# A change to a kernel

A Trainium2 kernel in raw Bass. Each change is traced through the code before it is run; then its result is given, and at the end why.

## The inputs

The reference program's inputs, by name, type and shape:

~~~text
L0_attn_hidden_states: float32 [4, 512, 512]
L0_attn_Wq: float32 [512, 2048]
L0_attn_Wk: float32 [512, 2048]
L0_attn_Wv: float32 [512, 2048]
L0_attn_Wo: float32 [2048, 512]
L0_attn_bo: float32 [512]
L0_ffn_gate_w: float32 [8, 512]
L0_ffn_gate_proj_w: float32 [8, 256, 512]
L0_ffn_up_proj_w: float32 [8, 256, 512]
L0_ffn_down_proj_w: float32 [8, 512, 256]
L0_c: float32 [4, 512]
L0_wmod: float32 [512, 3072]
L1_attn_W_in: float32 [1024, 512]
L1_attn_W_out: float32 [512, 1024]
L1_attn_A_theta: float32 [2, 512, 16]
L1_attn_B_real: float32 [2, 512, 16]
L1_attn_B_imag: float32 [2, 512, 16]
L1_attn_C_real: float32 [2, 512, 16]
L1_attn_C_imag: float32 [2, 512, 16]
L1_attn_norm_w: float32 [512]
L1_ffn_w_gate: float32 [512, 2048]
L1_ffn_w_up: float32 [512, 2048]
L1_ffn_w_down: float32 [2048, 512]
L1_c: float32 [4, 512]
L1_wmod: float32 [512, 3072]
~~~

## The kernel

This version passes the check below. Parts that the changes do not touch are left out, as marked.

~~~python
import math
from contextlib import ExitStack
import concourse.bass as bass
from concourse import mybir
F32 = mybir.dt.float32
F32R = mybir.dt.float32r
BF16 = mybir.dt.bfloat16
I32 = mybir.dt.int32
U32 = mybir.dt.uint32
ALU = mybir.AluOpType
ACT = mybir.ActivationFunctionType
AX_X = mybir.AxisListType.X
P = 128
NB = 4
S = 512
H = 512
NT = S // P
NC = H // P
GA = 8
GE = 8
GD = 4
HD = 64
VW = 2 * HD + 2
DS = 16
EPS = 1e-5
EPS_RMS = float(2.0 ** -23)
MAGIC = 1597463007.0
HI, LO = 0, 1
R_GA0, R_GB0, R_G1, R_R1, R_GB1, R_SB0, R_CB0 = range(7)
N_ROWS = 7
SA, CA, GAT, SB, CB, GBT = range(6)
COL_KIND = {(0, SA): 0, (0, CA): 1, (1, SA): 0, (1, CA): 1, (1, SB): 2, (1, CB): 3}
ROW_KIND = {(0, SB): R_SB0, (0, CB): R_CB0, (0, GAT): R_GA0, (0, GBT): R_GB0, (1, GAT): R_R1, (1, GBT): R_GB1}
MOD_PARTS = [(0, GAT), (0, SB), (0, CB), (0, GBT), (1, GAT), (1, SA), (1, CA), (1, SB), (1, CB), (1, GBT)]
# ... lines 35 to 41 stand in the diff
X0_AT, X0_COUNT = (0, 1, 0, 0), (16, 16, 32, 48)
ROW_LOADS = {"A": -32 * (GA - 1), "D": 32}
CAP = NB * S
MT = P
SLOTS = (2 * NB * S + GE * (MT - 1)) // MT
HS_ROWS = GE * CAP + NB * S
ZERO_ROWS = HS_ROWS // (4 * (GA - 2))
TAB_ROW, TAB_W, TAB_BUF, TAB_END, TAB_FIRST = range(5)
TABW = 40
HP = H + 4
NY = 4
NS = 8
SPARE = NY * P
ZW = ZERO_ROWS // P * HP // 8
# ... lines 56 to 89 left out
ROUTES = [("rt", 0), ("pf", 0)]
# ... lines 91 to 93 left out
def plan_ring():
    at, n = {("ln", 0, 0, 0): 0, ("ln", 0, 0, 1): 2}, 4
    size = {"tail": NT, "ln": NC // 2, "mod": 1, "rt": 1, "pf": 1, "res": NT}
    for stage, groups in (("A", GA), ("B", 0), ("C", 1), ("D", GD)):
        for part in FRONT + BACK if stage == "B" else []:
            at[part] = n
            n += size[part[0]]
        for g in range(groups):
            for b in range(NB):
                tail, ln = tail_of(stage, g, b), layernorms(stage, g, b)
                parts = [("tail", *tail)] if tail else []
                if ln:
                    halves = [("ln", *ln, 0), ("ln", *ln, 1)]
                    parts = halves[:1] + parts + halves[1:]
# ... lines 108 to 114 stand in the diff
                if (stage, g, b) == LAST_A:
                    parts = ROUTES + parts
                for part in parts:
                    at[part] = n
                    n += size[part[0]]
    at[("tail", "D", GD - 1, 3)] = n
    return at
RING = plan_ring()
def ln_end(k, b):
    return RING[("ln", k, b, 1)] + NC // 2
def ring_at(stage, g, b):
    if isinstance(g, int):
        return RING[("tail", stage, g, b)]
# ... lines 128 to 155 left out
def build(nc, x_in, wa, wbe, wdn, winout, coef, cT, wmod0, wmod1, gwT, bo, norm_w, out, rows_d_):
# ... lines 157 to 160 left out
    with ExitStack() as ctx:
        def sb(name, shape, dt=F32):
            return ctx.enter_context(nc.sbuf_tensor(name, shape, dt))
        def sem(name):
            return ctx.enter_context(nc.semaphore(name))
# ... lines 166 to 171 left out
        ident = sb("ident", [P, P])
# ... lines 173 to 176 left out
        gcol = sb("gcol", [P, NC, NB])
# ... lines 178 to 201 left out
                    a("pps", [P, 2, 256]), a("at", [P, 2, 2, 2, MT], F32R),
                    a("mst", [P, 8, 1024]), a("tab", [1, 5, TABW], I32), a("sm", [P, NS, 4]))
        (hT, hF, (hg, hts, sgs, pps, at, mst, tab, sm)) = shared(
            [lambda a: a("hT", [P, 2, NC, NB * S], F32R), lambda a: a("hF", [P, NC, NB * S]), over_hT])
        hold1 = sb("hold1", [P, 16384])
        def weights(a):
            return a("W1a", [P, 4096], F32R), a("W2", [P, 4096], F32R), a("w2_pad", [P, 16]), a("W1b", [P, 4096], F32R)
        def over_w2(a):
            return a("before_xw", [P, 4096]), a("xw", [P, NT, H])
        def over_mods(a):
            return a("before_mw", [P, 4096]), a("mw", [P, NC * H]), a("prow", [NB, 4, H])
        def over_x0(a):
            return a("before_x0", [P, 4096]), a("x0", [P, 2, NT, H])
# ... lines 215 to 221 stand in the diff
        def over_pro(a):
            return a("before_wm", [P, 2064]), a("wm", [P, 2, NC * H])
        def over_a(a):
            return (a("kt", [P, 2, 2, 256], F32R), a("vt", [P, 2, 2, 2, VW], F32R), a("qt", [P, 2, 2, S], F32R),
                    a("ot", [P, 2, 2, S], F32R), a("kvb", [P, 2, 2, P], F32R), a("rr", [P, 2, S]),
                    a("bor", [P, H]), a("colrow", [NB, H]))
        def over_ot(a):
            return a("before_num", [P, 5136]), a("num", [P, 2, S])
        def over_front(a):
            return a("h2", [P, 2, NT, HP])
        def over_slots(a):
            return a("before_yt", [P, 4128]), a("yt", [P, NY, H]), a("gbt", [P, NY, H])
        def over_c(a):
# ... lines 235 to 252 left out
        def scratch(at_, *shape):
# ... lines 254 to 257 left out
            elif len(shape) == 3:
# ... lines 259 to 302 left out
        row_stored = [sem(f"mod_row_stored{i}") for i in range(N_ROWS)]
        const_ready = sem("constants_ready")
        routing_consts = sem("routing_masks_ready")
        aconst = sem("stage_a_constants")
        pchain = sem("prologue_chain")
        stage_full = [sem(f"stage_full{i}") for i in range(2)]
        split_hi = sem("split_hi")
        split_done = sem("split_done")
        row_full = [sem(f"row_full{i}") for i in range(2)]
        crow_full = sem("crow_full")
        ring_full = sem("ring_full")
        ring_read = sem("ring_read")
        ring_done = sem("ring_done")
        ln_chain = sem("ln_chain")
# ... lines 317 to 324 stand in the diff
        pj_lo = sem("a_proj_lo")
        kvmm = sem("a_kv_accumulated")
        kvb_hi = sem("a_kvb_hi")
        kvb_lo = sem("a_kvb_lo")
        nn_full = sem("a_norm_num_full")
        n_out = sem("a_num_copied")
        x0_loaded = [sem(f"x_loaded_again{i}") for i in range(2)]
        acc_begun = sem("a_last_sum_begun")
        r_rec = sem("a_norm_inverted")
        o_num = sem("a_out_normalised")
        o_hi = sem("a_out_hi")
        o_lo = sem("a_out_lo")
        sum_done = sem("a_sum_completed")
        zero_ready = sem("zero_row_ready")
# ... lines 339 to 391 left out
        def _(sp):
# ... lines 393 to 413 left out
            def we_store(g, j):
                x = j % 2
                sp.wait_ge(split_done, split_e_at(g, j) + 1)
                for half in (HI, LO):
                    if j < 3:
                        sp.dma_start(ws_d[bass.ds(g - 1, 1), half, 2 * j:2 * j + 2, :, :].rearrange("a c p n -> p (a c) n"),
                                     esp[:, x, half, :].rearrange("p (c n) -> p c n", c=2).bitcast(F32)) \
                            .then_inc(e_stored[x], 16)
                    else:
                        sp.dma_start(ws_d[GE - 2:GE, half, bass.ds(g - 1, 1), :, :].rearrange("e a p n -> p (e a) n"),
                                     esp[:, x, half, :].rearrange("p (e n) -> p e n", e=2).bitcast(F32)) \
# ... lines 425 to 445 left out
            def load_expert(e):
# ... lines 447 to 449 left out
                elif e == 1:
# ... lines 451 to 480 left out
            def step_a(g, b):
# ... lines 482 to 496 left out
                if last:
# ... lines 498 to 500 left out
                    if b == 1:
                        mrow_load(0)
                        sp.wait_ge(row_stored[R_G1], 16)
                        for b_ in range(NB):
                            sp.dma_start(gcol[:, :, b_], rows_d[R_G1, b_, :].rearrange("(c p) -> p c", p=P),
# ... lines 506 to 587 left out
        def _(pe):
            def mm3(o, lhs, rhs, start, stop, **kw):
                pe.matmul(o, lhs(HI), rhs(HI), start=start, stop=False, **kw)
                pe.matmul(o, lhs(HI), rhs(LO), start=False, stop=False, **kw)
                return pe.matmul(o, lhs(LO), rhs(HI), start=False, stop=stop, **kw)
            def hcol(c, b, t):
                return lambda s: hT[:, s, c, b * S + t * P:b * S + (t + 1) * P]
# ... lines 595 to 603 left out
            def ln_transposes(ln, half):
                if ln is None:
                    return
                k, b = ln
                if half == 0:
                    pe.wait_ge(xn_ready, ln_index(k, b) + 1)
                for i in range(2):
                    n, c = RING[("ln", k, b, half)] + i, 2 * half + i
                    o = ring_slot(n, n % 2)
                    for t in range(NT):
                        last = pe.transpose(o[:, t * P:(t + 1) * P], xn_of(k, b)[:, t, c * P:(c + 1) * P], ident[:, :])
                    last.then_inc(ring_full, 1)
# ... lines 616 to 628 left out
            def prefix(b):
# ... lines 630 to 632 left out
                pe.matmul(o[:, 0:(NT + 1) * 8], upper[:, :], pmask.rearrange("p t e -> p (t e)"), start=True, stop=False,
                          skip_group_check=True)
                for t in range(NT):
                    last = pe.matmul(o[:, (t + 1) * 8:(NT + 1) * 8], ones[:, :],
                                     pmask[:, t:t + 1, :].to_broadcast([P, NT - t, 8]), start=False, stop=t == NT - 1,
                                     skip_group_check=True)
# ... lines 639 to 644 left out
            def mod_columns(o, r):
                for m in range(NC):
                    last = pe.transpose(o[:, m * NB:(m + 1) * NB], r[:, m * P:(m + 1) * P], ident[0:NB, 0:NB])
# ... lines 648 to 658 left out
            def warm_up(count):
                for _ in range(count):
                    pe.transpose(bank[4][:, 0:P], ident[:, :], ident[:, :])
            def pro():
# ... lines 663 to 671 left out
                ln_transposes((0, 0), 0)
                ln_transposes((0, 0), 1)
            def tail_a(g, b, n0):
# ... lines 675 to 678 left out
                for t in range(NT):
                    o = ring_slot(n0 + t, par_of("A", g, b, t))
                    for c in range(2):
                        last = mm3(o[:, :], lambda h, c=c: ot[:, h, c, t * P:(t + 1) * P],
# ... lines 683 to 690 left out
            def step_a(g, b):
# ... lines 692 to 701 left out
                def accumulate(t):
# ... lines 703 to 705 left out
                    for pair in range(2):
                        last = mm3(bank[4][:, pair * VW:(pair + 1) * VW],
                                   lambda h: kt[:, t % 2, h, pair * P:(pair + 1) * P],
                                   lambda h: vt[:, t % 2, h, pair, :],
                                   t == 0 and pair == 0, t == NT - 1, skip_group_check=True)
                    last.then_inc(kvmm, 1)
                for t in range(NT):
                    if not (first and b == 0 and t < 2):
                        pe.wait_ge(pj_lo, s * 6 + (t - 1))
                    for c in range(NC):
                        last = mm3(bank[t % 2][:, :], hcol(c, b, t), lambda h, c=c: wkv[:, h, c, :],
# ... lines 717 to 726 left out
                for pair in range(2):
                    pe.wait_ge(pj_lo, s * 6 + (3 + pair))
                    for c in range(NC):
                        last = mm3(bank[pair][:, :], lambda h, c=c: wq[:, h, c, pair * P:(pair + 1) * P],
# ... lines 731 to 734 left out
                    if first:
                        ln_transposes(ln, pair)
                if routing:
                    prefix(0)
                if not first:
                    ln_transposes(ln, 0)
                mod_products(g, b, 2)
                tails("A", g, b)
                if not first:
                    ln_transposes(ln, 1)
                pe.wait_ge(pj_lo, s * 6 + 6)
                pe.wait_ge(kvb_lo, s + 1)
                for pair in range(2):
                    if pair == 1 and not (first and b == 0):
                        pe.wait_ge(n_out, s * 2)
                    for i, (wl, wr) in enumerate(((HI, HI), (HI, LO), (LO, HI))):
# ... lines 751 to 755 left out
            def front():
                router(1)
                tail_a(GA - 1, 3, RING[("tail", *LAST_A)])
                ln_transposes((1, 2), 0)
                ln_transposes((1, 2), 1)
                prefix(1)
                router(2)
                ln_transposes((1, 3), 0)
                ln_transposes((1, 3), 1)
# ... lines 765 to 768 left out
            def rows_transpose(i):
# ... lines 770 to 772 left out
                for c in range(NC):
                    last = pe.transpose(bank[4][:, c * MT:(c + 1) * MT], hg[:, i % 3, 3 + c * P:3 + (c + 1) * P], ident[:, :])
                last.then_inc(th_full, 1)
            def gate_up(i):
# ... lines 777 to 785 left out
                for c in range(NC):
                    last = mm3(bank[i % 2][:, :], lambda s, c=c: hts[:, i % 2, s, c, :], lambda s, c=c: w(s, c),
# ... lines 788 to 793 left out
            def act_transpose(i):
# ... lines 795 to 797 left out
                for k in range(2):
                    last = pe.transpose(bank[5][:, k * MT:(k + 1) * MT], pps[:, i % 2, k * P:(k + 1) * P], ident[:, :])
                last.then_inc(ta_full, 1)
            def down(i):
# ... lines 802 to 806 left out
                for k in range(2):
                    last = mm3(bank[6 + i % 2][:, :], lambda s, k=k: at[:, i % 2, s, k, :], lambda s, k=k: w(s, k),
# ... lines 809 to 815 left out
                for i in range(SLOTS):
                    gate_up(i)
                    if i >= 1:
                        down(i - 1)
                act_transpose(SLOTS - 1)
                down(SLOTS - 1)
            def back():
                pe.wait_ge(m_scaled, 8)
                for half, banks in ((0, (0, 1)), (1, (4, 5))):
                    if half == 0:
                        pe.wait_ge(s_p, SLOTS)
                    for ic in range(8):
                        for j in range(2):
# ... lines 829 to 846 stand in the diff
                if b == 0:
                    pe.wait_ge(m_lo, 4)
                    pe.wait_ge(y_evac, SLOTS)
                for t in range(NT):
                    n = NT * b + t
                    if n >= 6:
                        pe.wait_ge(y_read, n - 5)
                    for c in range(NC):
                        last = mm3(bank[YB[n % 6]][:, :], hcol(c, b, t), lambda h, c=c: M[:, h, c, :],
                                   c == 0, c == NC - 1)
                    last.then_inc(y_full, 1)
                gated_h(b)
                for half in range(2):
                    ln_transposes(C_LNS[b], half)
            def tail_d(g, b, n0):
# ... lines 862 to 865 left out
                for t in range(NT):
                    o = ring_slot(n0 + t, par_of("D", g, b, t))
                    for r in range(4):
                        last = mm3(o[:, :], lambda h, r=r: ad[:, r, h, t * P:(t + 1) * P],
                                   lambda h, r=r: wdd[:, h, r, :], r == 0, r == 3)
                    last.then_inc(ring_full, 1)
            def step_d(g, b):
                s = g * NB + b
                first = isinstance(g, int) and g == 0
                if first:
                    need_h(3, b)
                for r in range(4):
                    if first and b == 0 and r < 2:
                        pe.wait_ge(y_read, (NT * NB - 4, NT * NB)[r])
                    if b == 0:
                        pe.wait_ge(split_done, split_d_at(g, r) + 1)
                    if not (first and b == 0 and r < 2):
                        pe.wait_ge(d_h, s * 4 + (r - 1))
                    for u, o, full in ((0, bank[r % 2], dg_full), (1, bank[4 + r % 2], du_full)):
                        for c in range(NC):
# ... lines 886 to 894 stand in the diff
            walk(pe, pro, step_a, front, slots, back, step_c, step_d, epi)
        @block.scalar
        def _(act):
            def load_row(stage_, g, b):
                kind = {"A": R_GA0, "D": R_GB1}[stage_]
                if b == 0 and isinstance(g, int) and g == (GA - 1 if stage_ == "A" else 0):
                    act.wait_ge(row_stored[kind], 16)
                if stage_ == "A":
                    if b >= 2:
                        act.wait_ge(ring_read, RING[("tail", "A", GA - 1, b - 2)] + NT)
                elif isinstance(g, int) and g == 0 and b < 2:
                    act.wait_ge(ring_read, RING[("tail", "A", GA - 1, b + 2)] + NT)
                elif b >= 2:
                    act.wait_ge(ring_read, ring_at(stage_, g, b - 2) + NT)
                elif isinstance(g, int):
# ... lines 910 to 914 left out
            def wsplit(count, j, dst):
                act.wait_ge(stage_full[j % 2], count)
                act.activation(dst, stage[:, j % 2, :], ACT.Copy).then_inc(split_hi, 1)
# ... lines 918 to 923 left out
            def split_e(g, j):
                wsplit((g - 1) * 64 + 16 * (j // 2 + 5), j, esp[:, j % 2, HI, :])
# ... lines 926 to 930 left out
            def ln_out(ln, half):
                if ln is None:
                    return
                k, b = ln
                n0 = RING[("ln", k, b, half)]
                if k == 0:
                    act.wait_ge(col_done, 2)
                elif k == 1:
                    act.wait_ge(ring_done, RING[("mod", 8, "col")] + 1)
                if n0 > 0:
                    act.wait_ge(ring_read, n0)
                for i in range(2):
                    n, c = n0 + i, 2 * half + i
                    act.wait_ge(ring_full, n + 1)
                    if n >= 2:
                        act.wait_ge(ring_done, n - 1)
                    if k == 1:
                        act.activation(hF[:, c, b * S:(b + 1) * S], TAIL[n % 2][:, :], ACT.Copy) \
                            .then_inc(ring_read, 1)
                        continue
                    act.activation(tmp[:, n % 2, :], TAIL[n % 2][:, :], ACT.Identity,
                                   scale=modc[:, k, 1, c, b:b + 1], bias=modc[:, k, 0, c, b:b + 1]) \
                        .then_inc(ring_read, 1)
                    act.wait_ge(ring_read, n + 1)
                    act.activation(hT[:, HI, c, b * S:(b + 1) * S], tmp[:, n % 2, :], ACT.Copy) \
                        .then_inc(h_hi, 1)
# ... lines 957 to 962 left out
            def pro():
# ... lines 964 to 968 left out
                ln_out((0, 0), 0)
                ln_out((0, 0), 1)
# ... lines 971 to 975 left out
            def out_hi(s, pair):
                act.wait_ge(o_num, s * 2 + (pair - 1))
                act.activation(ot[:, HI, pair, :], num[:, pair, :], ACT.Copy).then_inc(o_hi, 1)
            def num_out(s, pair):
# ... lines 980 to 983 left out
                act.activation(num[0:HD, pair, :], top[0:HD, :], ACT.Copy)
                act.activation(num[HD:P, pair, :], low[HD:P, :], ACT.Copy).then_inc(n_out, 1)
            def step_a(g, b):
# ... lines 987 to 992 left out
                for t in range(NT):
# ... lines 994 to 998 left out
                    act.activation(kt[:, t % 2, HI, :], bank[t % 2][:, 0:256], ACT.Relu)
                    act.activation(vt[:, t % 2, HI, :, 0:P],
                                   bank[t % 2][:, 256:512].rearrange("p (a n) -> p a n", a=2), ACT.Copy) \
# ... lines 1002 to 1023 left out
                for pair in range(2):
# ... lines 1025 to 1027 left out
                    act.activation(qt[:, HI, pair, :], bank[pair][:, :], ACT.Relu).then_inc(pj_hi, 1)
                    if first:
                        ln_out(ln, pair)
                if not first:
                    ln_out(ln, 0)
# ... lines 1033 to 1036 left out
                for lo in (0, HD):
                    q, other = slice(lo, lo + HD), slice(HD - lo, P - lo)
                    act.activation(kvb[q, HI, :, q], kv[q, :, q], ACT.Copy)
                    ins = act.activation(kvb[q, HI, :, other], kv[q, :, P:P + 1].to_broadcast([HD, 2, HD]), ACT.Copy)
                ins.then_inc(kvb_hi, 1)
                if not first:
                    ln_out(ln, 1)
# ... lines 1044 to 1049 left out
            def front():
# ... lines 1051 to 1054 left out
                ln_out((1, 2), 0)
                ln_out((1, 2), 1)
                router(2)
                ln_out((1, 3), 0)
                ln_out((1, 3), 1)
                router(3)
            def slots():
                def rows_hi(i):
# ... lines 1063 to 1065 left out
                    act.activation(hts[:, i % 2, HI, :, :], bank[4][:, :].rearrange("p (c n) -> p c n", c=NC), ACT.Copy) \
# ... lines 1067 to 1074 left out
                def act_hi(i):
# ... lines 1076 to 1078 left out
                    act.activation(at[:, i % 2, HI, :, :], bank[5][:, 0:2 * MT].rearrange("p (k n) -> p k n", k=2), ACT.Copy) \
# ... lines 1080 to 1093 left out
                for i in range(SLOTS):
# ... lines 1095 to 1097 left out
                        rows_hi(i + 1)
                    silu(i)
                    if i + 4 < SLOTS:
                        rows_load(i + 4)
                    if 16 <= i < 24:
                        if i == 16:
                            act.wait_ge(m_loaded, 16 * 8)
                        act.activation(mst[:, i - 16, 512:1024], mst[:, i - 16, 512:1024], ACT.Copy,
                                       scale=kcoef[:, i - 16:i - 15]).then_inc(m_scaled, 1)
                act_hi(SLOTS - 1)
            def back():
                act.wait_ge(dn_full, SLOTS)
                split_d(0, 0)
                split_d(0, 1)
# ... lines 1112 to 1127 stand in the diff
            def ln_scaled(k, b):
                p = (k - 2) * NB + b
                act.wait_ge(c_scaled, p + 1)
                if p >= 2:
                    act.wait_ge(ring_full, ln_end(2 + (p - 2) // NB, (p - 2) % NB))
                col = column((k, b))
                for t in range(NT):
                    last = act.activation(xn_of(k, b)[:, t, :], x[:, b * NT + t, :], ACT.Identity,
                                          scale=crs[:, col + t:col + t + 1], bias=cnm[:, col + t:col + t + 1])
                last.then_inc(xn_ready, 1)
            def squares(b):
                for t in range(NT):
                    n = NT * b + t
# ... lines 1141 to 1145 left out
            def step_c(b):
                if b > 0:
                    ln_scaled(*((2, 3), (3, 0), (3, 1))[b - 1])
                squares(b)
                if b == 0:
                    ln_scaled(2, 2)
# ... lines 1152 to 1155 left out
                if C_LNS[b]:
                    ln_out(C_LNS[b], 0)
                    ln_out(C_LNS[b], 1)
            def step_d(g, b):
# ... lines 1160 to 1162 left out
                def absolute(r):
                    act.wait_ge(d_h, s * 4 + (r + 1))
                    if r == 0:
                        if first and b == 0:
                            act.wait_ge(ring_full, ln_end(3, 3))
                        else:
                            act.wait_ge(d_sp, s * NSP)
                    act.activation(ab4[:, r, :], hh[:, r, :], ACT.Abs).then_inc(d_abs, 1)
                for r in range(4):
                    act.wait_ge(dg_full, s * 4 + (r + 1))
                    if first and b == 0 and r == 0:
                        act.wait_ge(y_full, NT * NB)
                    if not (first and b == 0):
                        act.wait_ge(d_lo, s * 4 + (r - 3))
                    act.activation(hh[:, r, :], bank[r % 2][:, :], ACT.Silu).then_inc(d_silu, 1)
# ... lines 1178 to 1193 stand in the diff
                    act.wait_ge(c_add, NT * NB)
                for r in range(4):
                    act.wait_ge(d_sp, s * NSP + (NSP - 3 + r))
                    act.activation(ad[:, r, HI, :], hh[:, r, :], ACT.Copy).then_inc(d_hi, 1)
                if b == 0:
                    split_d(g, 4)
                    split_d(g, 5)
            walk(act, pro, step_a, front, slots, back, step_c, step_d, lambda: None)
        @block.vector
        def _(dve):
            def link(ins, sem_, count):
                ins.then_inc(sem_, 1)
                dve.wait_ge(sem_, count)
# ... lines 1207 to 1220 left out
                    seq(dve.tensor_tensor(na[:, :], ve[:, :], rstd[:, :], ALU.mult), "ln")
# ... lines 1222 to 1238 left out
                seq(dve.tensor_scalar(ve[:, :], mv[:, :, 1], EPS, None, ALU.add), "ln")
                inv_sqrt()
            def ln_apply(k, b):
# ... lines 1242 to 1247 left out
                for t in range(NT):
                    last = dve.tensor_scalar(xn_of(k, b)[:, t, :], x[:, b * NT + t, :], mv[:, t, 0:1], rstd[:, t:t + 1],
                                             ALU.subtract, ALU.mult)
                last.then_inc(xn_ready, 1)
            def apply_rows(b):
# ... lines 1253 to 1261 left out
                for t in range(NT):
                    dve.scalar_tensor_tensor(out=xn_of(1, b)[:, t, :], in0=x[:, b * NT + t, :], scalar=mv[:, t, 0:1],
                                             in1=mrow[:, 0, :], op0=ALU.subtract, op1=ALU.mult).then_inc(ln_chain, 1)
# ... lines 1265 to 1287 left out
            def logits(b):
# ... lines 1289 to 1295 left out
                dve.tensor_tensor(lg[:, :, :], lg[:, :, :], m4[:, 0, :].unsqueeze(2).to_broadcast([P, NT, 8]),
                                  ALU.subtract).then_inc(rt_sub, 1)
# ... lines 1298 to 1332 left out
            def slot_table():
# ... lines 1334 to 1351 left out
                seq(tt(one(sv), one(si), one(sv), ALU.subtract), "rt")
# ... lines 1353 to 1360 left out
            def pro():
# ... lines 1362 to 1364 left out
                dve.memset(vt[:, :, HI, :, P:VW].bitcast(F32), 1.0)
                dve.memset(vt[:, :, LO, :, P:VW].bitcast(F32), 0.0).then_inc(aconst, 1)
# ... lines 1367 to 1379 left out
                for c in range(NC):
                    dve.wait_ge(h_hi, c + 1)
                    dve.tensor_tensor(hT[:, LO, c, 0:S], tmp[:, c % 2, :], hT[:, HI, c, 0:S].bitcast(F32),
                                      ALU.subtract).then_inc(ring_done, 1)
            def first_split(j):
# ... lines 1385 to 1387 left out
                dve.tensor_tensor(W1a[:, 2048 + j * 1024:3072 + j * 1024], stage[:, j, :],
                                  W1a[:, j * 1024:(j + 1) * 1024].bitcast(F32), ALU.subtract) \
                    .then_inc(split_done, 1)
            def tuple_coefficients():
# ... lines 1392 to 1396 left out
                seq(dve.tensor_tensor(cin[:, 1, :, :], cin[:, 1, :, :], cin[:, 2, :, :], ALU.subtract), "p")
# ... lines 1398 to 1449 left out
            def invert(s, pair, halves=(0, 1)):
                dve.wait_ge(n_out, s * 2 + (pair - 1))
                for half in halves:
                    h = slice(half * 256, (half + 1) * 256)
# ... lines 1454 to 1458 left out
            def out_lo(s, pair):
                dve.wait_ge(o_hi, s * 2 + (pair - 1))
                dve.tensor_tensor(ot[:, LO, pair, :], num[:, pair, :], ot[:, HI, pair, :].bitcast(F32),
                                  ALU.subtract).then_inc(o_lo, 1)
            def step_a(g, b):
# ... lines 1464 to 1467 left out
                for t in range(NT):
                    dve.wait_ge(pj_hi, s * 6 + (t + 1))
                    dve.scalar_tensor_tensor(out=kt[:, t % 2, LO, :], in0=bank[t % 2][:, 0:256], scalar=0.0,
                                             in1=kt[:, t % 2, HI, :].bitcast(F32), op0=ALU.max, op1=ALU.subtract)
                    dve.tensor_tensor(vt[:, t % 2, LO, :, 0:P],
                                      bank[t % 2][:, 256:512].rearrange("p (a n) -> p a n", a=2),
                                      vt[:, t % 2, HI, :, 0:P].bitcast(F32), ALU.subtract).then_inc(pj_lo, 1)
# ... lines 1475 to 1486 left out
                    elif first and t == 2 and ln:
                        ln_apply(*ln)
                    elif not first and t in (1, 2):
# ... lines 1490 to 1501 left out
                for pair in range(2):
                    dve.wait_ge(pj_hi, s * 6 + (5 + pair))
                    dve.scalar_tensor_tensor(out=qt[:, LO, pair, :], in0=bank[pair][:, :], scalar=0.0,
                                             in1=qt[:, HI, pair, :].bitcast(F32), op0=ALU.max,
                                             op1=ALU.subtract).then_inc(pj_lo, 1)
# ... lines 1507 to 1512 left out
                for lo in (0, HD):
                    q, other = slice(lo, lo + HD), slice(HD - lo, P - lo)
                    dve.tensor_tensor(kvb[q, LO, :, q], kv[q, :, q], kvb[q, HI, :, q].bitcast(F32), ALU.subtract)
                    last = dve.tensor_tensor(kvb[q, LO, :, other], kv[q, :, P:P + 1].to_broadcast([HD, 2, HD]),
                                             kvb[q, HI, :, other].bitcast(F32), ALU.subtract)
# ... lines 1518 to 1549 left out
            def slots():
                def rows_lo(i):
                    dve.wait_ge(th_hi, i + 1)
                    dve.tensor_tensor(hts[:, i % 2, LO, :, :], bank[4][:, :].rearrange("p (c n) -> p c n", c=NC),
                                      hts[:, i % 2, HI, :, :].bitcast(F32), ALU.subtract).then_inc(th_lo, 1)
# ... lines 1555 to 1562 left out
                def act_lo(i):
                    dve.wait_ge(at_hi, i + 1)
                    dve.tensor_tensor(at[:, i % 2, LO, :, :], bank[5][:, 0:2 * MT].rearrange("p (k n) -> p k n", k=2),
                                      at[:, i % 2, HI, :, :].bitcast(F32), ALU.subtract).then_inc(at_lo, 1)
# ... lines 1567 to 1576 left out
                    if i >= NY:
                        dve.wait_ge(us_done[i % NY], added(i - NY))
                    dve.scalar_tensor_tensor(out=yt[:, i % NY, :], in0=bank[6 + i % 2][:, :], scalar=sm[:, i % NS, 0:1],
                                             in1=gbt[:, i % NY, :], op0=ALU.mult, op1=ALU.mult).then_inc(y_evac, 1)
                rows_lo(0)
                tokens(0)
                for i in range(SLOTS):
                    if i >= 1:
                        act_lo(i - 1)
                    if i + 1 < SLOTS:
                        rows_lo(i + 1)
                        tokens(i + 1)
                    product(i)
                    if i >= 1:
# ... lines 1591 to 1603 stand in the diff
                else:
                    dve.wait_ge(c_add, NT * (b + 1))
                col = column((k, b))
                for t in range(NT):
                    last = dve.bn_stats(st6[:, t, :], x[:, b * NT + t, :])
                seq(last, "ln")
                for t in range(NT):
                    last = dve.bn_aggr(cmv[:, col + t, :], st6[:, t, :])
                seq(last, "ln")
            def c_scales(*whats):
                lns = [w for w in whats if w[0] != "y"]
                lo, hi = column(whats[0]), column(whats[-1]) + NT
                mid = lo + NT * len(lns)
                v, r, a_ = (m[:, lo:hi] for m in (cve, crs, cna))
                if lns:
                    seq(dve.tensor_scalar(cve[:, lo:mid], cmv[:, lo:mid, 1], EPS, None, ALU.add), "ln")
# ... lines 1620 to 1623 left out
                                          ALU.mult, ALU.add), "ln")
                seq(dve.tensor_scalar(r.bitcast(I32), v.bitcast(I32), -0.5, MAGIC, ALU.mult, ALU.add), "ln")
                for _ in range(3):
                    seq(dve.tensor_tensor(a_, v, r, ALU.mult), "ln")
                    seq(dve.scalar_tensor_tensor(out=a_, in0=a_, scalar=-0.5, in1=r, op0=ALU.mult, op1=ALU.mult), "ln")
                    seq(dve.scalar_tensor_tensor(out=r, in0=a_, scalar=1.5, in1=r, op0=ALU.add, op1=ALU.mult), "ln")
                if lns:
                    dve.scalar_tensor_tensor(out=cnm[:, lo:mid], in0=cmv[:, lo:mid, 0], scalar=-1.0, in1=crs[:, lo:mid],
                                             op0=ALU.mult, op1=ALU.mult).then_inc(c_scaled, len(lns))
            def matrix_lo(half):
                for j in range(2):
                    m = 2 * half + j
                    dve.wait_ge(m_hi, m + 1)
# ... lines 1637 to 1643 stand in the diff
                c_stats(2, 1)
                c_scales((2, 1))
                matrix_lo(1)
            def step_c(b):
                if b == 0:
                    c_stats(2, 2)
                    c_stats(2, 3)
                    c_scales((2, 2), (2, 3), ("y", 0))
                else:
                    c_stats(3, b - 1)
                    c_scales((3, b - 1), ("y", b))
                n0 = RING[("res", b)]
                for t in range(NT):
# ... lines 1657 to 1664 left out
                for t in range(NT):
                    n = NT * b + t
                    dve.scalar_tensor_tensor(out=yn[:, t, :], in0=bank[YB[n % 6]][:, :],
                                             scalar=crs[:, col + t:col + t + 1], in1=crow[:, :], op0=ALU.mult,
                                             op1=ALU.mult).then_inc(y_read, 1)
                for t in range(NT):
                    n = NT * b + t
                    dve.wait_ge(y_read, n + 1)
                    xt = x[:, n, :]
                    dve.tensor_tensor(xt, xt, yn[:, t, :], ALU.add).then_inc(c_add, 1)
            def step_d(g, b):
                s = g * NB + b
                for r in range(4):
# ... lines 1678 to 1684 stand in the diff
                def op(ins):
                    done[0] += 1
                    ins.then_inc(d_sp, 1)
                def after(k):
                    dve.wait_ge(d_sp, s * NSP + k)
                c01, c23, fa, fb, fs, ft = (fl[:, i, :] for i in range(6))
                a = [ab4[:, r, :] for r in range(4)]
                tt = dve.tensor_tensor
                dve.wait_ge(d_abs, s * 4 + 2)
                op(tt(c01, a[0], a[1], ALU.is_ge))
                op(tt(mx[:, :], a[0], a[1], ALU.max))
                tail_evac("D", g, b, 0)
                op(tt(a[0], a[0], a[1], ALU.min))
# ... lines 1698 to 1712 left out
                op(tt(fa, fs, c01, ALU.subtract))
                op(tt(fb, fs, c23, ALU.subtract))
# ... lines 1715 to 1722 left out
                if isinstance(g, int) and g == GD - 1 and b == NB - 1:
                    for r in range(4):
                        dve.wait_ge(d_hi, s * 4 + (r + 1))
                        dve.tensor_tensor(ad[:, r, LO, :], hh[:, r, :], ad[:, r, HI, :].bitcast(F32),
                                          ALU.subtract).then_inc(d_lo, 1)
# ... lines 1728 to 1732 left out
        def _(pool):
            def lo_part(dst, src, hi):
                return pool.tensor_tensor(dst, src, hi.bitcast(F32), ALU.subtract)
# ... lines 1736 to 1744 left out
            def split_e(g, j):
                wsplit(split_e_at(g, j), j, esp[:, j % 2, LO, :], esp[:, j % 2, HI, :])
# ... lines 1747 to 1758 left out
            def ln_out(ln, half):
                if ln is None:
                    return
                k, b = ln
                for i in range(2):
                    n, c = RING[("ln", k, b, half)] + i, 2 * half + i
                    if k == 1:
                        passed(n)
                        continue
                    pool.wait_ge(h_hi, hi_index(k, b) * NC + c + 1)
                    hs = slice(b * S, (b + 1) * S)
                    lo_part(hT[:, LO, c, hs], tmp[:, n % 2, :], hT[:, HI, c, hs]).then_inc(ring_done, 1)
# ... lines 1771 to 1791 left out
            def pro():
                pool.memset(ident[:, :], 0.0).then_inc(zeroed, 1)
                pool.wait_ge(zeroed, 1)
                pool.affine_select(out=ident[:, :], in_=ident[:, :], compare_op=ALU.not_equal, fill=1.0, base=0,
# ... lines 1796 to 1834 left out
            def mod_rows(g, b):
                for i in MOD_FINISH[b]:
# ... lines 1837 to 1842 left out
                    elif kind == R_CB0:
# ... lines 1844 to 1863 left out
            def step_a(g, b):
# ... lines 1865 to 1878 left out
                ln_out(ln, 0)
                if first:
                    ln_out(ln, 1)
# ... lines 1882 to 1894 left out
                if not first:
                    ln_out(ln, 1)
            def front():
# ... lines 1898 to 1900 left out
                ln_out((1, 2), 0)
                ln_out((1, 2), 1)
# ... lines 1903 to 1905 left out
                ln_out((1, 3), 0)
                ln_out((1, 3), 1)
# ... lines 1908 to 1945 left out
            def back():
                split_d(0, 0)
                split_d(0, 1)
                for b in range(2):
                    ln_out((2, b), 0)
                    ln_out((2, b), 1)
            def step_c(b):
                n0 = RING[("res", b)]
                for t in range(NT):
                    pool.wait_ge(ring_done, n0 + t)
                    pool.wait_ge(ring_read, n0 + t + 1)
                    pool.tensor_tensor(mark[:, 2:3], mark[:, 0:1], mark[:, 1:2], ALU.add).then_inc(ring_done, 1)
                if b == 3:
                    split_d(0, 2)
                    split_d(0, 3)
                ln_out(C_LNS[b], 0)
                ln_out(C_LNS[b], 1)
            def step_d(g, b):
                s = g * NB + b
                if b == 3 and not (isinstance(g, int) and g == GD - 1):
# ... lines 1966 to 1974 stand in the diff
                        break
                    pool.wait_ge(d_hi, s * 4 + (r + 1))
                    lo_part(ad[:, r, LO, :], hh[:, r, :], ad[:, r, HI, :]).then_inc(d_lo, 1)
                if b == 0:
                    split_d(g, 4)
                    split_d(g, 5)
            def epi():
                add_tail(("D", GD - 1, 3), RING[("tail", "D", GD - 1, 3)])
            walk(pool, pro, step_a, front, slots, back, step_c, step_d, epi)
def kernel(**inputs):
    import numpy as np
    import concourse.bacc as bacc
    from concourse.bass_utils import run_bass_kernel_spmd as run
# ... lines 1988 to 2024 left out
~~~

## The check

Each version is built for the chip and then run in the instruction-level simulator with its race detector on. The run must end, and the outputs must be finite and agree with the reference within bounds. A version can fail by a data race, a semaphore race, a deadlock, NaN or inf, wrong values, a read of memory that it has not written, or a refusal by the build. The simulator fills memory that was never written with NaN and refuses most reads of bytes that still belong to an earlier tile.

## Change 1, to the kernel above

~~~diff
--- before.py
+++ after.py
@@ -35,7 +35,7 @@
 MOD_FINISH = [(0, 1, 2), (3,), (4,), (9,)]
 MOD_PLACE = [(0, 0), (0, 1), (0, 2), (1, 0), (1, 2), (2, 0), (2, 1), (2, 2), (3, 0), (3, 2)]
 C_LNS = [(2, 2), (2, 3), (3, 0), None]
-D_LNS = {0: (3, 1), 1: (3, 2), 3: (3, 3)}
+D_LNS = [[(3, 1), (3, 2)], [(3, 3)], [], []]
 STATS = [(2, 0), (2, 1), (2, 2), (2, 3), ("y", 0), (3, 0), ("y", 1), (3, 1), ("y", 2), (3, 2), ("y", 3), (3, 3)]
 NSA, NSE, NSD = 4, 4, 6
 BASE_D = GA * NSA + (GA - 2) * NSE
@@ -108,7 +108,7 @@
                 if stage == "C":
                     parts = [("res", b)] + ([("ln", *C_LNS[b], h) for h in range(2)] if C_LNS[b] else [])
                 if (stage, g, b) == ("D", 0, 0):
-                    parts = [("ln", *ln, h) for ln in D_LNS.values() for h in range(2)]
+                    parts = [("ln", *ln, h) for lns in D_LNS for ln in lns for h in range(2)]
                 if stage == "A" and g == 0:
                     mods = [[("mod", *use) for use in mod_uses(0, b, k)] for k in range(3)]
                     parts = mods[0] + mods[1] + (halves if ln else []) + mods[2] + ([("tail", *tail)] if tail else [])
@@ -215,7 +215,7 @@
         def over_h1(a):
             return a("before_h1", [P, 6144]), a("h1", [P, NT, HP])
         def over_diag(a):
-            return a("before_dg", [P, 8208]), a("dg", [P, NB, 2, NC, P], F32R)
+            return a("before_dg", [P, 8208]), a("dg", [P, NB, NC, P])
         ((W1a, W2, _, W1b), WB, (_, xw), (_, mw, prow), (_, x0), (_, h1), (_, dg)) = shared(
             [weights, lambda a: a("WB", [P, 2, 2, 3072], F32R), over_w2, over_mods, over_x0, over_h1, over_diag])
         hold2 = sb("hold2", [P, 12304])
@@ -317,8 +317,7 @@
         xn_ready = sem("xn_ready")
         h_hi = sem("h_hi")
         gcol_full = sem("gate_columns_full")
-        dg_hi = sem("gate_diagonals_hi")
-        dg_lo = sem("gate_diagonals_lo")
+        dg_done = sem("gate_diagonals_done")
         c_scaled = sem("c_ln_scales_done")
         pj_full = sem("a_proj_full")
         pj_hi = sem("a_proj_hi")
@@ -829,18 +828,22 @@
                             m = 2 * half + j
                             last = pe.matmul(bank[banks[j]][:, :], mst[:, ic, m * P:(m + 1) * P], mst[:, ic, 512:1024],
                                              start=ic == 0, stop=ic == 7)
+                        if half == 1 and ic == 4:
+                            ln_transposes((2, 0), 0)
+                            ln_transposes((2, 0), 1)
                     last.then_inc(m_full, 1)
-                for b in range(2):
-                    for half in range(2):
-                        ln_transposes((2, b), half)
+                ln_transposes((2, 1), 0)
+                ln_transposes((2, 1), 1)
             def gated_h(b):
                 n0 = RING[("res", b)]
-                pe.wait_ge(dg_lo, NC * (b + 1))
+                pe.wait_ge(dg_done, NC * (b + 1))
                 for t in range(NT):
                     o = ring_slot(n0 + t, (n0 + t) % 2)
                     for c in range(NC):
-                        last = mm3(o[:, c * P:(c + 1) * P], hcol(c, b, t), lambda h, c=c: dg[:, b, h, c, :],
-                                   c == 0, c == NC - 1, skip_group_check=True)
+                        for h in (HI, LO):
+                            last = pe.matmul(o[:, c * P:(c + 1) * P], hcol(c, b, t)(h).bitcast(F32), dg[:, b, c, :],
+                                             start=c == 0 and h == HI, stop=c == NC - 1 and h == LO,
+                                             skip_group_check=True)
                     last.then_inc(ring_full, 1)
             def step_c(b):
                 need_h(2, b)
@@ -886,9 +889,10 @@
                             last = mm3(o[:, :], lambda h, c=c: gud[r // 2][:, r % 2, h, u, c, :], hrow(c, b),
                                        c == 0, c == NC - 1)
                         last.then_inc(full, 1)
-                    if first and b == 0 and r in D_LNS:
-                        ln_transposes(D_LNS[r], 0)
-                        ln_transposes(D_LNS[r], 1)
+                    if first and b == 0:
+                        for ln in D_LNS[r]:
+                            ln_transposes(ln, 0)
+                            ln_transposes(ln, 1)
                 tails("D", g, b)
             def epi():
                 tail_d(GD - 1, 3, RING[("tail", "D", GD - 1, 3)])
@@ -1112,16 +1116,16 @@
                 act.wait_ge(gcol_full, 16 * NB)
                 for b in range(NB):
                     for c in range(NC):
-                        act.activation(dg[:, b, HI, c, :], ident[:, :], ACT.Copy, scale=gcol[:, c, b:b + 1]) \
-                            .then_inc(dg_hi, 1)
+                        act.activation(dg[:, b, c, :], ident[:, :], ACT.Copy, scale=gcol[:, c, b:b + 1]) \
+                            .then_inc(dg_done, 1)
                 for half, banks in ((0, (0, 1)), (1, (4, 5))):
+                    if half == 1:
+                        ln_scaled(2, 0)
+                        ln_out((2, 0), 0)
+                        ln_out((2, 0), 1)
                     act.wait_ge(m_full, half + 1)
                     for j in range(2):
                         act.activation(M[:, HI, 2 * half + j, :], bank[banks[j]][:, :], ACT.Copy).then_inc(m_hi, 1)
-                    if half == 0:
-                        ln_scaled(2, 0)
-                ln_out((2, 0), 0)
-                ln_out((2, 0), 1)
                 ln_scaled(2, 1)
                 ln_out((2, 1), 0)
                 ln_out((2, 1), 1)
@@ -1178,16 +1182,16 @@
                     if b == 3 and not (isinstance(g, int) and g == GD - 1):
                         act.wait_ge(du_full, s * 4 + (r + 1))
                         split_d(g + 1, r)
-                    if first and b == 0:
-                        if r in D_LNS:
-                            if r > 0:
-                                ln_scaled(*D_LNS[r])
-                            ln_out(D_LNS[r], 0)
-                            ln_out(D_LNS[r], 1)
-                    elif r > 0:
+                    for ln in D_LNS[r] if first and b == 0 else []:
+                        if ln != (3, 1):
+                            ln_scaled(*ln)
+                        ln_out(ln, 0)
+                        ln_out(ln, 1)
+                    if first and b == 0 and r == 2:
+                        absolute(0)
+                    if r > (1 if first and b == 0 else 0):
                         absolute(r - 1)
-                for r in range(4) if first and b == 0 else (3,):
-                    absolute(r)
+                absolute(3)
                 if tail_of("D", g, b):
                     act.wait_ge(ring_full, ring_before("D", g, b) + NT)
                 if first and b == 0:
@@ -1591,13 +1595,6 @@
                         weighted(i - 1)
                 act_lo(SLOTS - 1)
                 weighted(SLOTS - 1)
-            def diagonals():
-                for b in range(NB):
-                    for c in range(NC):
-                        dve.wait_ge(dg_hi, b * NC + c + 1)
-                        dve.scalar_tensor_tensor(out=dg[:, b, LO, c, :], in0=ident[:, :], scalar=gcol[:, c, b:b + 1],
-                                                 in1=dg[:, b, HI, c, :].bitcast(F32), op0=ALU.mult,
-                                                 op1=ALU.subtract).then_inc(dg_lo, 1)
             def c_stats(k, b):
                 if k == 2:
                     dve.wait_ge(x_back[b], 16)
@@ -1637,7 +1634,6 @@
                     dve.tensor_tensor(M[:, LO, m, :], bank[((0, 1), (4, 5))[half][j]][:, :], M[:, HI, m, :].bitcast(F32),
                                       ALU.subtract).then_inc(m_lo, 1)
             def back():
-                diagonals()
                 c_stats(2, 0)
                 c_scales((2, 0))
                 matrix_lo(0)
@@ -1678,7 +1674,7 @@
                     dve.wait_ge(du_full, s * 4 + (r + 1))
                     dve.wait_ge(d_silu, s * 4 + (r + 1))
                     dve.tensor_tensor(hh[:, r, :], hh[:, r, :], bank[4 + r % 2][:, :], ALU.mult).then_inc(d_h, 1)
-                    if isinstance(g, int) and g == 0 and b == 0 and r == 1:
+                    if isinstance(g, int) and g == 0 and b == 0 and r == 0:
                         c_stats(3, 3)
                         c_scales((3, 3))
                 done = [0]
@@ -1966,9 +1962,10 @@
                     for j in range(4):
                         split_d(g + 1, j)
                 if isinstance(g, int) and g == 0 and b == 0:
-                    for ln in D_LNS.values():
-                        ln_out(ln, 0)
-                        ln_out(ln, 1)
+                    for lns in D_LNS:
+                        for ln in lns:
+                            ln_out(ln, 0)
+                            ln_out(ln, 1)
                 tails("D", g, b)
                 for r in range(4):
                     if isinstance(g, int) and g == GD - 1 and b == NB - 1:
~~~

### Trace

1. Hunks in order.
- `D_LNS` becomes four lists: (3,1),(3,2) at r=0, (3,3) at r=1, none after.
- `plan_ring` flattens `D_LNS`; the ring order stays (3,1),(3,2),(3,3).
- `dg` goes from `[P, NB, 2, NC, P]` F32R to `[P, NB, NC, P]` F32.
- `dg_hi` and `dg_lo` are replaced by `dg_done`.
- PE `back`: the transposes of (2,0) move into the half-1 matrix loop after `ic == 4`; those of (2,1) follow the loop.
- PE `gated_h`: two fp32 matmuls per c in place of `mm3`.
- PE `step_d`: loops over `D_LNS[r]`.
- ACT `back`: one `dg` write per (b,c); both `ln_out` halves of (2,0) move ahead of the wait for `m_full` 2.
- ACT `step_d`: `ln_scaled`, `ln_out` and `absolute` are rearranged.
- DVE: `diagonals` is removed; the statistics of (3,3) move from r=1 to r=0.
- Pool `step_d`: nested loop in the same order.

2. Ring order. The old values gave (3,1),(3,2),(3,3) at r=0,1,3, and the new flattening gives the same six halves. PE issues (3,1),(3,2) at r=0 and (3,3) at r=1; ACT and Pool follow the same sequence. The numbering of slots is therefore consistent among the three engines.

3. `dg`. Is every byte that is read written first? ACT writes `dg[:, b, c, :]` for 4×4 pairs, one `dg_done` increment each, 16 in all. PE waits `pe.wait_ge(dg_done, NC * (b + 1))`: 4, 8, 12, 16, in ACT's write order. Increments attached to engine instructions fire on completion, so block b is complete. Size falls from 4096 to 2048 elements per partition, so space shrinks.

4. `gated_h` arithmetic. Both operands are fp32: `hcol(c, b, t)(h).bitcast(F32)` and `dg[:, b, c, :]`. The sum over h gives (hHI + hLO)·g, the full product. The start flag is set only for c=0 and HI. Per the Trainium skill's PSUM page, that first matmul clears the bits of the whole bank; later c blocks occupy disjoint columns, find clear bits and overwrite with HI, then add LO. For c=3 LO, stop is set. The values are right.

5. Removed `diagonals`. Its wait on `dg_hi` and its `dg_lo` increments go with it; the only printed user of `dg_lo` was `gated_h`. DVE `back` then starts at `c_stats(2, 0)`, which has its own wait on `x_back[b]`. The wait for `gcol_full` remains on ACT, the only reader of `gcol` for the diagonals. This closes.

6. `back`, liveness. ACT: half 0 waits `m_full` 1, copies `M` blocks 0 and 1, then `ln_scaled(2, 0)` waits `c_scaled` 1. DVE produces that in `c_scales((2, 0))` before `matrix_lo(0)`, so no cycle forms there. PE runs half 1 for ic 0 to 4, then waits `xn_ready`, which ACT's `ln_scaled` supplies. ACT's `ln_out` then waits `ring_full` from those transposes. Pool runs `split_d(0, 0)`, `split_d(0, 1)`, then `ln_out((2, 0), …)`. PE resumes ic 5 to 7 and increments `m_full` to 2, on which ACT waits only afterwards. Nothing printed makes a cycle.

7. `back`, PSUM. The transposes land in `ring_slot` banks. Half 1 accumulates in banks 4 and 5. The ring banks' numbers are in left-out lines, though the ring's accesses use `TAIL[n % 2]`. The question stays unsettled by printed lines and is not used.

8. `back`, SBUF. Does the earlier `ln_out` write over something PE still needs? The allocation reads `(hT, hF, (hg, hts, sgs, pps, at, mst, tab, sm)) = shared([... a("hT", [P, 2, NC, NB * S], F32R) ..., over_hT])`. So `mst` `[P, 8, 1024]` lies over `hT`. PE reads `mst[:, ic, m * P:(m + 1) * P]` and `mst[:, ic, 512:1024]` for ic 5, 6, 7 after the inserted transposes. Before the change, ACT waited `m_full` 2 ahead of `ln_out((2, 0), 0)`, so all `mst` reads were over. That cover is now gone.

9. Do the bytes meet? `hT` is 16384 elements per partition. For b=0 the HI writes cover 0–511, 2048–2559, 4096–4607, 6144–6655; the LO writes cover 8192–8703, 10240–10751, 12288–12799, 14336–14847. Let O be the start of `mst`. Blocks 5 to 7 cover O+5120 to O+8191, 3072 elements. The write windows recur every 2048 elements up to 14847, so any such span within their reach contains part of one.

10. Value of O. The tuple holds `hg`, `hts`, `sgs`, `pps`, `at` before `mst`. `hts` as indexed is 2·2·4·128 = 2048, `pps` is 512, `at` is 1024; `hg` has three slots with columns through 515, about 1548. That makes 5132 plus `sgs`, whose shape is in a left-out line. With `sgs` of 512, O is about 5644 and block 6 covers about 11788–12811; the LO write for c=2 at 12288–12799 falls at about its columns 500–1011, nearly all of them in the `512:1024` moving operand. Only O of 9728 or more would avoid every window, so `sgs` would need nearly 4600 elements per partition. Nothing in its place beside `pps` suggests that.

11. Is there another order? The LO write for c=2 is Pool's `lo_part(hT[:, LO, c, hs], tmp[:, n % 2, :], hT[:, HI, c, hs])` behind `pool.wait_ge(h_hi, …)`. `h_hi` follows ACT's `ring_full` wait, met by the transposes after ic 4. PE's program order covers ic 0–4 only; HI c=3 at 6144 falls in block 0 and is safe. The matmuls of ic 6 have no increment before `m_full` 2, and neither ACT nor Pool has waited on it. The Trainium skill's overview says that engines run in parallel and that unsynchronised access to the same memory is a hazard. The read at ic 6 and Pool's write are unordered.

12. `step_d`. ACT r=0: `ln_out((3,1))`, `ln_scaled(3,2)`, whose `c_scaled` comes from DVE `step_c(3)`. At r=1, `ln_scaled(3,3)` needs DVE's r=0 statistics, which follow `d_h` 1. At r=2, `absolute(0)` waits `ln_end(3,3)`, already issued by PE at r=1, then `absolute(1)`; r=3 gives `absolute(2)`, and `absolute(3)` follows. Each runs once. DVE's r=1 needs `du_full` 2, issued before the (3,3) transposes. No cycle shows.

13. Weighing. Diagonals, gating sums and the down-stage reorder hold. The lasting fault is Pool's `hT` write over `mst` blocks that PE reads in the rest of half 1. It is unordered on every schedule; if the write came early, values would spoil too, but the race detector should report first. The forecast is a data race.

Verdict before the run: it fails with a data race (chance of passing: 8 in 100).

### Result

The version failed with a data race.

~~~text
RaceCondition: Single-core race (core 0)
WRITE(hT) without proper synchronization with prior op READ(mst) which is PE instruction #5526, but this WRITE is only synchronized with PE instructions through #5518.
Prior Instruction I-7738 :  PE Matmult out=[dt.float32@bank5_set:[[512, 128], [1, 512]]] in=[dt.float32@mst_set+6656:[[8192, 128], [1, 512]], dt.float32@mst_set+6528:[[8192, 128], [1, 128]]] start_tensor_calc=False stop_tensor_calc=False tile_size=(128, 128) tile_position=(0, 0) 
Current Instruction I-17873 :  PL TensorTensor wait:S[h_hi]>=19 out=[dt.float32r@hT_set+12288:[[16384, 128], [1, 512]]] in=[dt.float32@tmp_set:[[1024, 128], [1, 512]], dt.float32@hT_set+4096:[[16384, 128], [1, 512]]] op=AluOpType.subtract  update:S[ring_done]++1
~~~

## Trying a fix

Steps 8 to 11 found this. Column 12288 of `hT` is Pool's LO write for c=2, behind `h_hi` 19; `mst` +6656 and +6528 are ic 6, m=3. #5518 ends the c=2 transposes and #5526 is eight later, so the transposes must follow the whole loop.

~~~diff
--- before.py
+++ after.py
@@ -829,8 +829,7 @@
                             last = pe.matmul(bank[banks[j]][:, :], mst[:, ic, m * P:(m + 1) * P], mst[:, ic, 512:1024],
                                              start=ic == 0, stop=ic == 7)
-                        if half == 1 and ic == 4:
-                            ln_transposes((2, 0), 0)
-                            ln_transposes((2, 0), 1)
                     last.then_inc(m_full, 1)
+                ln_transposes((2, 0), 0)
+                ln_transposes((2, 0), 1)
                 ln_transposes((2, 1), 0)
                 ln_transposes((2, 1), 1)
~~~

Every `mst` read now precedes the (2,0) transposes on PE, so `ring_full` covers it for ACT's HI writes and `h_hi` carries that to Pool's LO writes. No count or space changes, and ACT's order stays free of a cycle, since PE reaches `m_full` 2 without waiting on it. The remaining risk is a hidden second fault in the diagonals, the early `ln_out` or the reordered `step_d`, which the run never reached; it looks modest. Chance of passing: 84 in 100.

The patched version passed the check.

The pass confirms that moving the transposes cures the race. ACT's `ln_out` calls keep their place ahead of the wait for `m_full` 2, but their wait for `ring_full` now holds them until PE has finished the matrix loop. Given up is the overlap of the transposes and of `ln_out` with half 1; `ln_scaled(2, 0)` may still run beside it. "must follow the whole loop" is more than the message shows: it names ic 6, and whether ic 7 also shares bytes with the writes rests on the start of `mst`, which the printed lines do not fix. That #5518 ends the c=2 transposes is likely, not shown: four transposes of c=3 and four matmuls of ic 5 and 6 make the eight, but `ring_slot` is left out. "which the run never reached" is wrong for the early `ln_out`, since the message reports its Pool part, and for ACT's `dg` writes, which precede it in ACT's order. The patched version was not run on a chip.

## Why change 1 failed

A semaphore raised in mid-loop does not order what its engine issues after it. The message shows this: the write is ordered after PE's instructions only through #5518, and the read is #5526. The Trainium skill's overview calls such unsynchronised access to the same memory a hazard. Before the change PE issued these transposes after the matrix loop, and ACT waited for `m_full` 2 before `ln_out`. On a chip an early Pool write would put LO parts into operands of M; whether the timing allows it is not run.

The trace in hindsight. Steps 8 to 11 decided it, and they hold. Step 10 had to assume the shapes of `hg` and `sgs`, which are left out. Its start of about 5644 lies inside the range of 5121 to 6271 elements into `hT` that the message allows, so the finding does not rest on that guess. The patched version keeps the single-copy `dg`, the fp32 gating sums and the `step_d` reorder, so the closings in steps 2 to 5 and 12 hold under the check. The patched version no longer has the (2,0) transposes inside the open accumulation of step 7.

To carry over. When work is moved ahead of a wait to overlap with another engine's loop, check which buffers of the loop share bytes with what the moved work reads or writes. Where they do and either side writes, every such access must still be ordered by some wait.
